# A relational graph layer with normalization and a feed-forward block

A Trainium2 kernel in raw Bass, and a series of changes to it. Each change is traced through the code, then its result is given.

The kernel normalizes `x`, turns the edges into one-hot and weighted-key tiles, and lets PE accumulate a per-relation adjacency in `psA`, block by block and in groups of `HB` blocks. Each group is multiplied with the node features into `G_banks`, and per-tile relation products, degree scaling, layer norm and a feed-forward block follow. Most float32 operands are split into a high and a low part: Scalar writes most of the high parts, Vector or Pool subtracts to get the low parts, and PE sums the products. A count of window violations becomes `flag`, which selects a slower general path. SP streams weights through three `stage` slots, and all ordering between engines is by explicit semaphores such as `hT_b`, `blk_in`, `w_hi` and `split(u)`.

## The inputs

The reference program's inputs, by name, type and shape:

~~~text
x: float32 [625, 512]
src: int32 [20625]
dst: int32 [20625]
edge_type_4: int32 [20625]
edge_weight: float32 [20625]
L0_gnn_W_self: float32 [512, 512]
L0_gnn_b_self: float32 [512]
L0_gnn_W_rel: float32 [4, 512, 512]
L0_gnn_b_rel: float32 [4, 512]
L0_gnn_ln1_g: float32 [512]
L0_gnn_ln1_b: float32 [512]
L0_gnn_ln2_g: float32 [512]
L0_gnn_ln2_b: float32 [512]
L0_gnn_W_ffn1: float32 [512, 1024]
L0_gnn_b_ffn1: float32 [1024]
L0_gnn_W_ffn2: float32 [1024, 512]
L0_gnn_b_ffn2: float32 [512]
~~~

## The kernel

This version passes the check below. Parts that the changes do not touch are left out, as marked.

~~~python
from contextlib import ExitStack
import concourse.bass as bass
from concourse import mybir
F32 = mybir.dt.float32
F32R = mybir.dt.float32r
F16 = mybir.dt.float16
I32 = mybir.dt.int32
ALU = mybir.AluOpType
ACT = mybir.ActivationFunctionType
AX = mybir.AxisListType
P = 128
LO_SCALE = 4096.0
EPS = 1e-5
def gnn_layer(nc, x, src, dst, etype, ew, W_self, b_self, W_rel, b_rel, ln1_g, ln1_b, ln2_g, ln2_b,
              W1, b1, W2, b2, out):
    N, D = x.shape
    E = src.shape[0]
    R = W_rel.shape[0]
    F = W1.shape[1]
    KD = D // P
    KF = F // P
    NT = -(-N // P)
    NP = NT * P
    ROWS = [min(P, N - c * P) for c in range(NT)]
    EK = N // 5
    ET = E // EK
    EG = 3
    EP = ET // EG
    BW = 16
    BC = BW * R
    NB = NP // BW
    HB = 4
    HC = HB * BC
    HD = HB * BW
    NQ = NB // HB
    SL = 6
    RATE = round(EK * N / E)
    LAG, LEAD = 7, 6
    WINDOW = [(max(0, RATE * j - LAG), min(BW, RATE * j + LEAD)) for j in range(SL)]
    WD = max(hi - lo for lo, hi in WINDOW)
    W0 = [min(lo, BW - WD) for lo, _ in WINDOW]
    WK = WD * R
    RING = 2 * SL
    LATE = 2 * HB
    assert EK * ET == E and EG * EP == ET and R * EK <= 512
    UC = 1024
    EARLY = 3
    FG = [(0, 3 * P), (3 * P, NP - 3 * P)]
    base = nc.sbuf_base + (-nc.sbuf_base) % 64
    def sb(name, shape, dt, kb):
        return nc.alloc_sbuf_tensor_at(name, shape, dt, offset=base + int(kb * 1024))
# ... lines 52 to 66 left out
    G_lo = sb("G_lo", [P, KD, R, P], F32R, 135)
    h32 = sb("h32", [P, NT, D], F32, 127)
    hT = [sb("hT0", [P, 2, KD, P], F32R, 56), sb("hT1", [P, 2, KD, P], F32R, 137)]
    h_hi = sb("h_hi", [P, NT, D], F32R, 143)
# ... lines 71 to 82 left out
    ones_r = sb("ones_r", [P, P], F32R, 195.75)
    ones = ones_r[:, :].bitcast(F32)
    key_off = sb("key_off", [P, NB, 4], F32, 196.25)
    SB = 3
    slot = sb("slot", [P, SB, 4, SL], F32, 196.875)
# ... lines 88 to 95 left out
    TF = sb("TF", [EP, 4, EG * EK], F32, 108)
# ... lines 97 to 140 left out
    psA = nc.alloc_psum_tensor("psA", [P, NT, 512], F32)
    psG = nc.alloc_psum_tensor("psG", [P, 2, 512], F32)
    psX = nc.alloc_psum_tensor("psX", [P, 512], F32)
    ctx = ExitStack()
    with ctx:
        def sem(name):
            return ctx.enter_context(nc.semaphore(name))
# ... lines 148 to 239 left out
        U_SELF, U_REL = 2, 2 + 2 * R
# ... lines 241 to 246 left out
        NU = len(units)
        def stage_view(u):
            v = stage[:, u % 3, :]
            return v if U_REL <= u < U_W1 else v.rearrange("p (k n) -> p k n", k=2)
        def ring(b):
            i = b % 2 if b < LATE else (b - LATE) % 3
            if i == 2:
                return onehot_3[:, :, :], wkey_3[:, :, :]
            return onehot[:, i * SL:(i + 1) * SL, :], wkey[:, i * SL:(i + 1) * SL, :]
        def ring_free(eng, b):
            if b >= LATE + 3:
                eng.wait_ge(blk_used, b - 2)
            elif b == LATE + 2:
                eng.wait_ge(*split(U_REL - 1))
                eng.wait_ge(*split(U_REL - 2))
                eng.wait_ge(*split(1))
            elif b >= 2:
                eng.wait_ge(blk_used, b - 1)
        LAST_3 = max(b for b in range(LATE, NB) if (b - LATE) % 3 == 2)
        DVE_UNITS = [1] + list(range(U_REL, U_W1))
        POOL_UNITS = [u for u in range(NU) if u not in DVE_UNITS]
        def split(u):
            if u in DVE_UNITS:
                return w_lo_dve, DVE_UNITS.index(u) + 1
            return w_lo, POOL_UNITS.index(u) + 1
        def f32(ap):
            return ap.bitcast(F32)
        def G_banks(q):
            return (psG if q < NQ - 1 else psA[:, 0:2, :])[:, :, :].rearrange("p b (k n) -> p (b k) n", k=2)
        def U_bank(i):
            return psA[:, (i + 2) % NT, :]
        def self_bank(c):
            return [psX[:, :], psG[:, 1, :]][c % 2]
        def ybank(c):
            return [psG[:, 0, :], psG[:, 1, :], psX[:, :]][c % 3]
        def low_part(eng, u):
            eng.wait_ge(w_hi, u + 1)
            done = split(u)[0]
            eng.tensor_tensor(units[u][2], stage_view(u), f32(units[u][1]), ALU.subtract).then_inc(done, 1)
        def ln1_pool(c):
            g, pool, m = nc.gpsimd, nc.gpsimd, ROWS[c]
            pool.wait_ge(ln1_v, c + 1)
            g.tensor_scalar(ve1[0:m], mv1[0:m, 1:2], EPS, None, ALU.add).then_inc(ln1_s, 1)
            pool.wait_ge(ln1_s, 2 * c + 1)
            g.tensor_tensor(rs1[0:m], ve1[0:m], mhalf[0:m, 0:1], ALU.pow).then_inc(ln1_r, 1)
            pool.wait_ge(xhat_in, c + 1)
            g.tensor_tensor(tbuf[0:m, :], tbuf[0:m, :], g1_bc[0:m, :], ALU.mult).then_inc(ln1_s, 1)
            pool.wait_ge(ln1_s, 2 * c + 2)
            g.tensor_tensor(x1[0:m, c, :], tbuf[0:m, :], b1_bc[0:m, :], ALU.add).then_inc(x1_in, 1)
        def ln1_act(c):
            a, m = nc.scalar, ROWS[c]
            a.wait_ge(ln1_n, c + 1)
            a.activation(tbuf[0:m, :], tbuf[0:m, :], ACT.Identity, scale=rs1[0:m], bias=nm1[0:m]).then_inc(xhat_in, 1)
        def turn_act(c):
            a, m = nc.scalar, ROWS[c]
            a.wait_ge(xT_ps, c + 1)
            a.copy(x1T_hi[:, :, c * P:c * P + m],
                   psX[:, :].rearrange("p (k m) -> p k m", k=KD)[:, :, 0:m]).then_inc(xT_a, 1)
        @block.sync
        def _(sp):
            sp.dma_start(raw[:, 1, :], dst.rearrange("(p e) -> p e", p=EP)).then_inc(dst_in, 16)
            sp.dma_start(raw[:, 2, :], etype.rearrange("(p e) -> p e", p=EP)).then_inc(edges_in, 16)
            for c in range(NT):
                sp.dma_start(h32[0:ROWS[c], c, :], x[c * P:c * P + ROWS[c], :]).then_inc(x_in[c], 16)
            for u in range(NU):
                if u == 3:
                    for buf, vec in ((bself_bc, b_self), (g1_bc, ln1_g), (b1_bc, ln1_b)):
                        row = vec.rearrange("(a d) -> a d", a=1)
                        sp.dma_start(buf[:, :], row.broadcast_to([P, D])).then_inc(consts_in, 16)
                    sp.dma_start(brel_sb[:, :], b_rel).then_inc(consts_in, 16)
                    with nc.allow_non_contiguous_dma("bias by partition"):
                        sp.dma_start(bf1, b1.rearrange("(f p) -> p f", p=P)).then_inc(consts_in, 16)
                if u >= 3:
                    sp.wait_ge(*split(u - 3))
                if u == U_REL:
                    sp.wait_ge(blk_used, LAST_3 + 1)
                sp.dma_start(stage_view(u), units[u][0]).then_inc(stage_in[u % 3], 16)
            sp.wait_ge(W_ps, NT)
            for c in range(NT):
                sp.dma_start(x_again[0:ROWS[c], c, :], x[c * P:c * P + ROWS[c], :]).then_inc(late_in, 16)
            for buf, v in ((g2_bc, ln2_g), (b2_bc, ln2_b), (bf2_bc, b2)):
                sp.dma_start(buf[:, :], v.rearrange("(a d) -> a d", a=1).broadcast_to([P, D])).then_inc(late_in, 16)
            for c in range(NT):
                sp.wait_ge(y_out, c + 1)
                sp.dma_start(out[c * P:c * P + ROWS[c], :], ybuf[0:ROWS[c], c % 2, :]).then_inc(out_done[c % 2], 16)
            for i in range(2):
                sp.wait_ge(out_done[i], 16 * len(range(i, NT, 2)))
        @block.gpsimd
        def _(pool):
            chain = [0]
            def link(ins):
                chain[0] += 1
                ins.then_inc(pchain, 1)
                pool.wait_ge(pchain, chain[0])
            g = nc.gpsimd
            g.iota(iota_blk[:, :], [[BW, NB]], base=0, channel_multiplier=0, allow_small_or_imprecise_dtypes=True)
            g.iota(negt, [[-1, EG]], base=0, channel_multiplier=-EG, allow_small_or_imprecise_dtypes=True)
            g.memset(mhalf, -0.5)
            g.memset(ones[:, :], 1.0).then_inc(blk_iotas, 1)
            g.iota(iota_src[:, :], [[1, NP]], base=0, channel_multiplier=0, allow_small_or_imprecise_dtypes=True)
            for j in range(SL):
                g.iota(iota_win[:, j, :], [[1, WK]], base=W0[j] * R, channel_multiplier=0,
                       allow_small_or_imprecise_dtypes=True)
            link(g.memset(key_off[:, :, :], 0.0))
            g.iota(key_off[:, :, 1], [[BC, NB]], base=0, channel_multiplier=0, allow_small_or_imprecise_dtypes=True)
            link(g.memset(ident[:, :], 0.0))
            g.affine_select(out=ident[:, :], in_=ident[:, :], compare_op=ALU.not_equal, fill=1.0, base=0,
                            pattern=[[-1, P]], channel_multiplier=1)
            g.memset(zeros[:, :], 0.0).then_inc(iotas, 1)
            pool.wait_ge(xstat, 1)
            link(g.tensor_scalar(var_e, mv[:, :, 1], EPS, None, ALU.add))
            g.tensor_tensor(rstd, var_e, mhalf, ALU.pow).then_inc(xrstd, 1)
            low_part(pool, 0)
            pool.wait_ge(consts_in, 16 * 5)
            for c in range(NT):
                m = ROWS[c]
                pool.wait_ge(h_act, c + 1)
                g.tensor_tensor(x1[0:m, c, :], h32[0:m, c, :], bself_bc[0:m, :], ALU.add).then_inc(h_bs, 1)
            for c in range(NT):
                m = ROWS[c]
                pool.wait_ge(h_his, c + 1)
                g.tensor_tensor(h_lo[0:m, c, :], h32[0:m, c, :], f32(h_hi[0:m, c, :]), ALU.subtract).then_inc(h_los, 1)
            for u in range(U_SELF, U_REL):
                if u == U_REL - 2:
                    pool.wait_ge(self_ps, NT)
                low_part(pool, u)
            for c in range(NT):
                ln1_pool(c)
            pool.wait_ge(W_ps, NT)
            for u in range(U_W1, NU):
                low_part(pool, u)
            pool.wait_ge(late_in, 16 * (NT + 3))
            for c in range(NT):
                m = ROWS[c]
                pool.wait_ge(xT_ps, c + 1)
                g.tensor_tensor(x_again[0:m, c, :], x_again[0:m, c, :], b2_bc[0:m, :], ALU.add)
                g.tensor_tensor(x1[0:m, c, :], x1[0:m, c, :], bf2_bc[0:m, :], ALU.add).then_inc(x1b, 1)
            for c in range(NT):
                m, b = ROWS[c], c % 2
                pool.wait_ge(ln2_v, c + 1)
                link(g.tensor_scalar(ve2[0:m, b:b + 1], mv2[0:m, b, 1:2], EPS, None, ALU.add))
                g.tensor_tensor(rs2[0:m, b:b + 1], ve2[0:m, b:b + 1], mhalf[0:m, 0:1], ALU.pow).then_inc(ln2_r, 1)
        @block.scalar
        def _(act):
            a = nc.scalar
            act.dma_start(raw[:, 3, :], ew.bitcast(I32).rearrange("(p e) -> p e", p=EP)).then_inc(edges_in, 16)
            act.dma_start(raw[:, 0, :], src.rearrange("(p e) -> p e", p=EP)).then_inc(edges_in, 16)
            def high_part(u):
                act.wait_ge(stage_in[u % 3], 16 * (u // 3 + 1))
                if u == U_REL:
                    act.wait_ge(blk_used, NB)
                if u == U_W1:
                    act.wait_ge(G_ps, 2 * NQ)
                a.copy(units[u][1], stage_view(u)).then_inc(w_hi, 1)
            act.wait_ge(blk_iotas, 1)
            a.activation(nm1, ones[:, 0:1], ACT.Relu).then_inc(table_in, 1)
            act.wait_ge(edges_in, 16 * 3)
            a.copy(w16[:, :], raw[:, 3, :].bitcast(F32)).then_inc(w_high_in, 1)
# ... lines 405 to 408 left out
            high_part(1)
            act.wait_ge(xnmr, 1)
            def h_of(c):
                m = ROWS[c]
                a.activation(h32[0:m, c, :], h32[0:m, c, :], ACT.Relu, scale=rstd[0:m, c:c + 1],
                             bias=nmr[0:m, c:c + 1]).then_inc(h_act, 1)
            def h_high(c):
                a.copy(h_hi[0:ROWS[c], c, :], h32[0:ROWS[c], c, :]).then_inc(h_his, 1)
            def hT_high(c):
                m = ROWS[c]
                act.wait_ge(hT_ps, c + 1)
                if c >= 2:
                    act.wait_ge(self_ps, c - 1)
                a.copy(hT[c % 2][:, 0, :, 0:m],
                       psG[:, 0, :].rearrange("p (k m) -> p k m", k=KD)[:, :, 0:m]).then_inc(hT_a, 1)
            def onehot_last(b):
                act.wait_ge(gath, b + 1)
                if b == 0:
                    act.wait_ge(iotas, 1)
                ring_free(act, b)
                if b >= 1:
                    act.wait_ge(oh_act, b)
                a.activation(away[0:EK, :], iota_src[0:EK, :], ACT.Abs, scale=-1.0,
                             bias=slot[0:EK, b % SB, 0, SL - 1:SL]).then_inc(away_in, 1)
                act.wait_ge(away_in, b + 1)
                a.activation(ring(b)[0][0:EK, SL - 1, :], away[0:EK, :], ACT.Relu, scale=-1.0,
                             bias=ones[0:EK, 0:1]).then_inc(oh_act, 1)
            h_of(0)
            h_of(1)
# ... lines 438 to 452 left out
            def A_low_weights(q):
                act.wait_ge(A_ps, q + 1)
                if q >= 1:
                    act.wait_ge(AT_b, q)
                a.mul(A32[:, :, :], psA[:, :, HC:2 * HC], 1.0 / LO_SCALE).then_inc(A_lo_ev, 1)
            def A_high(q):
                act.wait_ge(A_ev, q + 1)
                if q >= 2:
                    act.wait_ge(G_ps, 2 * (q - 1))
                a.copy(AT_hi[:, q % 2, :, :], A32[:, :, :]).then_inc(AT_a, 1)
            def G_high(q, banks):
                act.wait_ge(G_ps, 2 * q + banks[-1] + 1)
                if q == 0:
                    act.wait_ge(h_bs, NT)
                    act.wait_ge(h_los, NT)
                    act.wait_ge(self_ps, NT)
                if q % 2 == 0 and q >= 2:
                    act.wait_ge(W_ps, q // 2)
                h, k0, k1 = q % 2, 2 * banks[0], 2 * banks[-1] + 2
                a.copy(G_hi[:, k0:k1, :, h * HD:(h + 1) * HD],
                       G_banks(q)[:, k0:k1, :].rearrange("p k (d r) -> p k r d", r=R)).then_inc(G_a, len(banks))
            A_low_weights(0)
            onehot_last(HB + 1)
# ... lines 476 to 481 left out
            for q in range(NQ):
                b, after, more = HB * (q + 2), q + 1 < NQ, q + 2 < NQ
                if q % 2 == 0:
# ... lines 485 to 492 left out
                    if more:
                        onehot_last(b + 1)
                        onehot_last(b + 2)
                    else:
                        for u in range(U_REL, U_REL + KD - 1):
                            high_part(u)
                else:
                    G_high(q, [0, 1])
                    if more:
# ... lines 502 to 529 left out
        def _(dve):
            v = nc.vector
            chain = [0]
            def link(ins):
                chain[0] += 1
                ins.then_inc(dchain, 1)
                dve.wait_ge(dchain, chain[0])
            def firsts(q):
                return [dve.value_load(f_i32[0:1, HB * q + i:HB * q + i + 1], min_val=0, max_val=ET)
                        for i in range(HB)]
            v.memset(small[:, 0:45], 0.0)
            dve.wait_ge(dst_in, 16)
            dst_t = raw[:, 1, :].rearrange("p (g e) -> p g e", g=EG)
            link(v.tensor_reduce(dmax, dst_t, AX.X, ALU.max))
            dve.wait_ge(blk_iotas, 1)
            blk3 = iota_blk[0:EP, :].unsqueeze(1).broadcast_to([EP, EG, NB])
            dmax3 = dmax.unsqueeze(2).broadcast_to([EP, EG, NB])
            v.tensor_tensor(ind[:, :, :], blk3, dmax3, ALU.is_gt).then_inc(find, 1)
            dve.wait_ge(fcnt, 1)
            v.tensor_copy(f_i32[:, 0:NB], psX[:, 0:NB]).then_inc(first_in, 1)
            v.tensor_copy(fcol[:, :], psX[:, 0:NB]).then_inc(first_in, 1)
            v.memset(fields[:, :, ET:ET + SL], -1.0)
            def row_stats(c):
                dve.wait_ge(x_in[c], 16)
                return v.bn_stats(stats[0:ROWS[c], c, :], h32[0:ROWS[c], c, :])
            dve.wait_ge(edges_in, 16 * 3)
            v.scalar_tensor_tensor(out=TF[:, 1, :], in0=raw[:, 1, :], scalar=float(R), in1=raw[:, 2, :],
                                   op0=ALU.mult, op1=ALU.add)
            row_stats(0)
            dve.wait_ge(w_high_in, 2)
            link(v.tensor_tensor(TF[:, 3, :], raw[:, 3, :].bitcast(F32), TF[:, 2, :], ALU.subtract))
            v.tensor_scalar(TF[:, 3, :], TF[:, 3, :], LO_SCALE, None, ALU.mult).then_inc(efields, 1)
            for c in range(1, NT):
                i = row_stats(c)
            dve.wait_ge(first_in, 1)
            r = firsts(0)
            link(i)
            for c in range(NT):
                i = v.bn_aggr(mv[0:ROWS[c], c, :], stats[0:ROWS[c], c, :])
            i.then_inc(xstat, 1)
            link(v.tensor_reduce(dmin, dst_t, AX.X, ALU.min))
            v.tensor_tensor(from_max[:, :, :], blk3, dmax3, ALU.subtract)
            link(v.tensor_tensor(from_min[:, :, :], blk3, dmin.unsqueeze(2).broadcast_to([EP, EG, NB]), ALU.subtract))
            link(v.scalar_tensor_tensor(out=ov[:, :, :], in0=from_min[:, :, :], scalar=float(-BW), in1=ind[:, :, :],
                                        op0=ALU.is_gt, op1=ALU.is_gt))
# ... lines 575 to 577 left out
            v.scalar_tensor_tensor(out=nmr, in0=mv[:, :, 0], scalar=-1.0, in1=rstd, op0=ALU.mult,
                                   op1=ALU.mult).then_inc(xnmr, 1)
            def pick(b, first):
                if b >= SB:
                    dve.wait_ge(oh_act, b - SB + 1)
                off = key_off[0:EK, b, :].unsqueeze(2).broadcast_to([EK, 4, SL])
                v.tensor_tensor(slot[0:EK, b % SB, :, :], fields[0:EK, :, bass.ds(first, SL)], off,
                                ALU.subtract).then_inc(gath, 1)
            def build(b):
                dve.wait_ge(gath, b + 1)
                f = slot[0:EK, b % SB, :, :]
                v.tensor_tensor(keq[0:EK, b % 2, :, :], iota_win[0:EK, :, :],
                                f[:, 1, :].unsqueeze(2).broadcast_to([EK, SL, WK]), ALU.is_equal).then_inc(keq_in, 1)
                ring_free(dve, b)
                if (b + 1) % HB:
                    pick(b + 1, r[(b + 1) % HB])
                oh, wk = ring(b)
                for j in range(SL - 1):
                    v.tensor_scalar(oh[0:EK, j, :], iota_src[0:EK, :], f[:, 0, j:j + 1], None, ALU.is_equal)
                dve.wait_ge(keq_in, b + 1)
                v.tensor_tensor(wk[0:EK, :, :].rearrange("e s (h n) -> e s h n", h=2),
                                keq[0:EK, b % 2, :, :].unsqueeze(2).broadcast_to([EK, SL, 2, WK]),
                                f[:, 2:4, :].rearrange("e h s -> e s h").unsqueeze(3).broadcast_to([EK, SL, 2, WK]),
                                ALU.mult).then_inc(blk_in, 1)
            def low_A(q):
                dve.wait_ge(AT_a, q + 1)
                if q >= 2:
                    dve.wait_ge(G_ps, 2 * (q - 1))
                v.tensor_tensor(AT_lo[:, q % 2, :, :], A32[:, :, :], f32(AT_hi[:, q % 2, :, :]),
                                ALU.subtract).then_inc(AT_b, 1)
            def evac_A(q):
                dve.wait_ge(A_lo_ev, q + 1)
                v.tensor_tensor(A32[:, :, :], psA[:, :, 0:HC], A32[:, :, :], ALU.add).then_inc(A_ev, 1)
            def evac_G(q, banks):
                h, k0, k1 = q % 2, 2 * banks[0], 2 * banks[-1] + 2
                dve.wait_ge(G_a, 2 * q + banks[-1] + 1)
                v.tensor_tensor(G_lo[:, k0:k1, :, h * HD:(h + 1) * HD],
                                G_banks(q)[:, k0:k1, :].rearrange("p k (d r) -> p k r d", r=R),
                                f32(G_hi[:, k0:k1, :, h * HD:(h + 1) * HD]), ALU.subtract).then_inc(G_b, len(banks))
            def evac_D(q):
                h = q % 2
                dve.wait_ge(D_ps, q + 1)
                v.tensor_tensor(A_diag[0:R, :, :], psX[0:R, 0:HC].rearrange("p (d r) -> p d r", r=R),
                                ident[0:R, 0:R].unsqueeze(1).broadcast_to([R, HD, R]), ALU.mult).then_inc(D_m, 1)
                if q % 2 == 0 and q >= 2:
                    dve.wait_ge(W_ps, q // 2)
                dve.wait_ge(D_m, q + 1)
                v.tensor_reduce(D4[:, h * HD:(h + 1) * HD], A_diag[0:R, :, :], AX.X, ALU.add).then_inc(D_ev, 1)
            def inv_deg(c):
                m = ROWS[c]
                dve.wait_ge(deg_ps, c + 1)
                v.tensor_scalar(rdeg[0:m, c:c + 1], psG[0:m, 0, 0:1], 1.0, None, ALU.max).then_inc(deg_m, 1)
                dve.wait_ge(deg_m, c + 1)
                v.reciprocal(rdeg[0:m, c:c + 1], rdeg[0:m, c:c + 1]).then_inc(deg_ev, 1)
            def ln1_a(c):
                m = ROWS[c]
                dve.wait_ge(W_ps, c + 1)
                dve.wait_ge(deg_ev, c + 1)
                if c >= 1:
                    dve.wait_ge(x1_in, c)
                v.scalar_tensor_tensor(out=tbuf[0:m, :], in0=psX[0:m, :], scalar=rdeg[0:m, c:c + 1],
                                       in1=x1[0:m, c, :], op0=ALU.mult, op1=ALU.add).then_inc(t_out, 1)
                dve.wait_ge(t_out, 2 * c + 1)
                v.bn_stats(st1[0:m], tbuf[0:m, :]).then_inc(t_out, 1)
                dve.wait_ge(t_out, 2 * c + 2)
                v.bn_aggr(mv1[0:m], st1[0:m]).then_inc(ln1_v, 1)
            def ln1_b(c):
                m = ROWS[c]
                dve.wait_ge(ln1_r, c + 1)
                v.scalar_tensor_tensor(out=nm1[0:m], in0=mv1[0:m, 0:1], scalar=-1.0, in1=rs1[0:m],
                                       op0=ALU.mult, op1=ALU.mult).then_inc(ln1_n, 1)
            def turn_low(c):
                m = ROWS[c]
                dve.wait_ge(xT_a, c + 1)
                v.tensor_tensor(x1T_lo[:, :, c * P:c * P + m],
                                psX[:, :].rearrange("p (k m) -> p k m", k=KD)[:, :, 0:m],
                                f32(x1T_hi[:, :, c * P:c * P + m]), ALU.subtract).then_inc(xT_b, 1)
            def general(q):
                with dve.If(flag > 0):
                    dve.wait_ge(blk_used, HB * (q + 1))
                    with dve.Fori(0, ET) as t:
# ... lines 659 to 668 left out
                        i.then_inc(gen_in, 1)
                        dve.wait_ge(gen_used, t + (q * ET + 1))
            def self_low(c):
                m = ROWS[c]
                dve.wait_ge(hT_a, c + 1)
                v.tensor_tensor(hT[c % 2][:, 1, :, 0:m], psG[:, 0, :].rearrange("p (k m) -> p k m", k=KD)[:, :, 0:m],
                                f32(hT[c % 2][:, 0, :, 0:m]), ALU.subtract).then_inc(hT_b, 1)
            def self_add(c):
                m = ROWS[c]
                dve.wait_ge(self_ps, c + 1)
                dve.wait_ge(h_bs, c + 1)
                v.tensor_tensor(x1[0:m, c, :], self_bank(c)[0:m], x1[0:m, c, :], ALU.add).then_inc(self_ev, 1)
            dve.wait_ge(eT, 1)
            for b in range(2):
                i = v.tensor_copy(
                    fields[0:EK, 2 * b:2 * b + 2, 0:ET].rearrange("e f (p g) -> e f g p", g=EG),
                    psA[0:EK, b, 0:2 * ET].rearrange("e (f g p) -> e f g p", f=2, g=EG))
                i.then_inc(turned, 1)
            dve.wait_ge(first_in, 2)
            link(v.tensor_tensor(uu[:, :, :], fcol[0:EP, :].unsqueeze(1).broadcast_to([EP, EG, NB]),
                                 negt.unsqueeze(2).broadcast_to([EP, EG, NB]), ALU.add))
            v.scalar_tensor_tensor(out=miss[:, 0, :, :], in0=uu[:, :, :], scalar=0.5, in1=ov[:, :, :],
                                   op0=ALU.is_gt, op1=ALU.mult)
            v.scalar_tensor_tensor(out=from_max[:, :, :], in0=uu[:, :, :], scalar=float(RATE), in1=from_max[:, :, :],
                                   op0=ALU.mult, op1=ALU.subtract)
            link(v.scalar_tensor_tensor(out=from_min[:, :, :], in0=uu[:, :, :], scalar=float(-RATE),
                                        in1=from_min[:, :, :], op0=ALU.mult, op1=ALU.add))
            v.scalar_tensor_tensor(out=miss[:, 1, :, :], in0=from_max[:, :, :], scalar=LEAD - 0.5, in1=ov[:, :, :],
                                   op0=ALU.is_gt, op1=ALU.mult)
            link(v.scalar_tensor_tensor(out=miss[:, 2, :, :], in0=from_min[:, :, :], scalar=LAG + 0.5, in1=ov[:, :, :],
                                        op0=ALU.is_gt, op1=ALU.mult))
            v.tensor_reduce(vsum, miss[:, :, :, :].rearrange("p a g b -> p (a g b)"), AX.X, ALU.add).then_inc(viol, 1)
            self_low(0)
            low_part(dve, 1)
            dve.wait_ge(iotas, 1)
            dve.wait_ge(turned, 2)
            pick(0, r[0])
            build(0)
            dve.wait_ge(vcnt, 1)
            v.tensor_copy(f_i32[:, NB:NB + 1], psA[:, NT - 1, 0:1]).then_inc(regs_in, 1)
            dve.wait_ge(regs_in, 1)
            flag = dve.value_load(f_i32[0:1, NB:NB + 1], min_val=0, max_val=1 << 20)
            self_low(1)
            build(1)
            self_add(0)
            self_low(2)
            build(2)
            r = firsts(1)
            pick(HB, r[0])
            self_add(1)
            self_low(3)
            build(3)
            self_add(2)
            self_low(4)
            general(0)
            build(HB)
            evac_A(0)
            build(HB + 1)
            following = firsts(2)
            low_A(0)
            build(HB + 2)
            r = following
            pick(2 * HB, r[0])
            build(HB + 3)
            self_add(NT - 2)
            self_add(NT - 1)
# ... lines 735 to 737 left out
            for q in range(NQ):
                c, b = q // 2, HB * (q + 2)
                after, more = q + 1 < NQ, q + 2 < NQ
                if q % 2 == 0:
                    if more:
                        build(b)
                    evac_G(q, [0])
                    evac_A(q + 1)
                    if more:
                        build(b + 1)
                        following = firsts(q + 3)
                    if q >= 2:
# ... lines 750 to 753 left out
                    if more:
                        build(b + 2)
                else:
                    evac_D(q)
                    evac_G(q, [0, 1])
                    if more:
                        build(b)
                        evac_A(q + 1)
                        build(b + 1)
                        if q + 3 < NQ:
                            following = firsts(q + 3)
                        inv_deg(c)
                        low_A(q + 1)
                        build(b + 2)
                        if q + 3 < NQ:
                            r = following
                            pick(HB * (q + 3), r[0])
                        ln1_a(c)
                    elif after:
# ... lines 773 to 801 left out
            for c in range(NT):
# ... lines 803 to 813 left out
                if c >= 2:
                    dve.wait_ge(out_done[b], 16 * (c // 2))
                v.scalar_tensor_tensor(out=ybuf[0:m, b, :], in0=t2buf[0:m, b, :], scalar=rs2[0:m, b:b + 1],
                                       in1=x_again[0:m, c, :], op0=ALU.mult, op1=ALU.add).then_inc(y_out, 1)
        @block.tensor
        def _(pe):
            def mm(o, l, r, start, stop=False):
                return nc.tensor.matmul(o, l, r, start=start, stop=stop, skip_group_check=True)
            pe.wait_ge(blk_iotas, 1)
# ... lines 823 to 825 left out
            i.then_inc(fcnt, 1)
            pe.wait_ge(iotas, 1)
            pe.wait_ge(efields, 1)
            pe.wait_ge(srcs, 1)
# ... lines 830 to 835 left out
            def turn_h(c):
                m = ROWS[c]
                pe.wait_ge(h_act, c + 1)
                if c >= 1:
                    pe.wait_ge(hT_b, c)
                for k in range(KD):
                    i = nc.tensor.transpose(psG[:, 0, k * P:k * P + m], h32[0:m, c, k * P:(k + 1) * P],
                                            ident[0:m, 0:m])
                i.then_inc(hT_ps, 1)
            def self_product(c):
                m = ROWS[c]
                pe.wait_ge(hT_b, c + 1)
                pe.wait_ge(*split(0))
                pe.wait_ge(*split(1))
                if c >= 2:
                    pe.wait_ge(self_ev, c - 1)
                t, o = hT[c % 2], self_bank(c)[0:m]
                for k in range(KD):
                    mm(o, t[:, 0, k, 0:m], wself_hi[:, k, :], k == 0)
                    mm(o, t[:, 1, k, 0:m], wself_hi[:, k, :], False)
                    i = mm(o, t[:, 0, k, 0:m], wself_lo[:, k, :], False, k == KD - 1)
                i.then_inc(self_ps, 1)
            def build(q, blocks):
                for i in blocks:
                    b = HB * q + i
                    pe.wait_ge(blk_in, b + 1)
                    pe.wait_ge(oh_act, b + 1)
                    for j in range(SL):
                        oh, wk = ring(b)
                        lo, hi = WINDOW[j]
                        c0, c1 = (i * BW + lo) * R, (i * BW + hi) * R
                        keys = wk[0:EK, j, :].rearrange("e (h n) -> e h n", h=2)
                        keys = keys[:, :, (lo - W0[j]) * R:(hi - W0[j]) * R]
                        for t in range(NT):
                            o = psA[:, t, :].rearrange("p (h n) -> p h n", h=2)[:, :, c0:c1]
                            last = mm(o, oh[0:EK, j, t * P:(t + 1) * P], keys,
                                      i == 0 and j == 0, i == HB - 1 and j == SL - 1)
                    last.then_inc(blk_used, 1)
            def finish_A(q):
                with pe.If(flag > 0):
                    pe.wait_ge(gen_in, q * ET + 1)
                    general_tile(True).then_inc(gen_used, 1)
                    with pe.Fori(1, ET) as t:
                        pe.wait_ge(gen_in, t + (q * ET + 1))
                        general_tile(False).then_inc(gen_used, 1)
                mm(psA[0:64, NT - 1, 0:2], zeros[:, :], zeros[:, 0:2], False, True).then_inc(A_ps, 1)
            def general_tile(start):
                for t in range(NT):
                    i = mm(psA[:, t, :], onehot[0:EK, 0, t * P:(t + 1) * P], gkey[0:EK], start)
                return i
            def G_hi_A(q, k):
                if 1 <= q < NQ - 1:
                    pe.wait_ge(G_b, 2 * (q - 1) + k // 2 + 1)
                pe.wait_ge(AT_a, q + 1)
                o = G_banks(q)[:, k, :]
                for s in range(NT):
                    m = ROWS[s]
                    mm(o, h_hi[0:m, s, k * P:(k + 1) * P], AT_hi[0:m, q % 2, s, :], k % 2 == 0 and s == 0)
                    mm(o, h_lo[0:m, s, k * P:(k + 1) * P], AT_hi[0:m, q % 2, s, :], False)
            def G_lo_A(q, k):
                pe.wait_ge(AT_b, q + 1)
                o = G_banks(q)[:, k, :]
                for s in range(NT):
                    m = ROWS[s]
                    last = mm(o, h_hi[0:m, s, k * P:(k + 1) * P], AT_lo[0:m, q % 2, s, :], False, s == NT - 1)
                if k % 2 == 1:
                    last.then_inc(G_ps, 1)
            def degrees(q):
                pe.wait_ge(AT_b, q + 1)
                if q >= 1:
                    pe.wait_ge(D_ev, q)
                for s in range(NT):
                    m = ROWS[s]
                    mm(psX[:, 0:HC], ones_r[0:m, :], AT_hi[0:m, q % 2, s, :], s == 0)
                    i = mm(psX[:, 0:HC], ones_r[0:m, :], AT_lo[0:m, q % 2, s, :], False, s == NT - 1)
                i.then_inc(D_ps, 1)
            def turn_x1(c):
                m = ROWS[c]
                pe.wait_ge(x1_in, c + 1)
                for k in range(KD):
                    i = nc.tensor.transpose(psX[:, k * P:k * P + m], x1[0:m, c, k * P:(k + 1) * P], ident[0:m, 0:m])
                i.then_inc(xT_ps, 1)
            def ffn1_hi(i, group, tiles, start):
                g0, n = group
                f, o = i % KF, U_bank(i)[:, 0:n]
                for k in tiles:
                    w = W1_hi[:, k, f * P:(f + 1) * P]
                    mm(o, w, x1T_hi[:, k, g0:g0 + n], start and k == 0)
                    mm(o, w, x1T_lo[:, k, g0:g0 + n], False)
            def rel_product(c):
                m = ROWS[c]
                pe.wait_ge(D_ev, 2 * c + 2)
                mm(psX[0:m, :], D4[:, 0:m], brel_sb[:, :], True)
                pe.wait_ge(G_a, 4 * c + 4)
                for r in range(R):
                    if c == 0:
                        pe.wait_ge(*split(U_SELF + 2 * r + 1))
                    for k in range(KD):
                        mm(psX[0:m, :], G_hi[:, k, r, 0:m], wrel_hi[:, r, k, :], False)
                        mm(psX[0:m, :], G_hi[:, k, r, 0:m], wrel_lo[:, r, k, :], False)
                pe.wait_ge(G_b, 4 * c + 4)
                mm(psG[0:m, 0, 0:1], D4[:, 0:m], ones[0:R, 0:1], True, True).then_inc(deg_ps, 1)
                for r in range(R):
                    for k in range(KD):
                        i = mm(psX[0:m, :], G_lo[:, k, r, 0:m], wrel_hi[:, r, k, :], False,
                               r == R - 1 and k == KD - 1)
                i.then_inc(W_ps, 1)
            turn_h(0)
            turn_h(1)
            pe.wait_ge(viol, 1)
            pe.wait_ge(turned, 2)
            mm(psA[:, NT - 1, 0:1], ones[0:EP, :], vsum, True, True).then_inc(vcnt, 1)
            self_product(0)
            pe.wait_ge(regs_in, 1)
            flag = pe.value_load(f_i32[0:1, NB:NB + 1], min_val=0, max_val=1 << 20)
            for i in range(HB):
                build(0, range(i, i + 1))
                if i + 2 < NT:
                    turn_h(i + 2)
                if i + 1 < HB:
                    self_product(i + 1)
            finish_A(0)
            self_product(NT - 1)
            for q in range(NQ):
                c, after = q // 2, q + 1 < NQ
                pe.wait_ge(A_ev, q + 1)
                if q % 2 == 0:
                    build(q + 1, range(0, 2))
                    if q == 0:
                        pe.wait_ge(h_los, NT)
                    else:
                        pe.wait_ge(deg_ev, c)
                    for k in range(0, 2):
                        G_hi_A(q, k)
                        G_lo_A(q, k)
                    build(q + 1, range(2, 4))
                    finish_A(q + 1)
                    if q == 0:
                        pe.wait_ge(self_ev, NT)
                    for k in range(2, KD):
                        G_hi_A(q, k)
                        G_lo_A(q, k)
                        if k == 2 and q >= 2:
                            turn_x1(c - 1)
                else:
                    if after:
                        build(q + 1, range(0, 1))
                    for k in range(0, 2):
                        G_hi_A(q, k)
                    if after:
                        build(q + 1, range(1, 2))
                    if q >= 3:
                        pe.wait_ge(xT_b, c)
# ... lines 989 to 994 left out
                    if after:
                        build(q + 1, range(2, 4))
                        finish_A(q + 1)
                    else:
                        pe.wait_ge(w_hi, U_REL + KD - 1)
                        for f in range(EARLY):
                            ffn1_hi(f, FG[0], range(0, KD - 1), True)
                    rel_product(c)
            i = 0
            for g in range(len(FG)):
                if g == 1:
                    pe.wait_ge(xT_b, NT)
# ... lines 1007 to 1025 left out
            for c in range(NT):
                m = ROWS[c]
                pe.wait_ge(U_b, KF if c < 3 else 2 * KF)
                if c >= 3:
                    pe.wait_ge(ln2_v, c - 2)
# ... lines 1031 to 1037 left out
_INS = ["x", "src", "dst", "edge_type_4", "edge_weight", "L0_gnn_W_self", "L0_gnn_b_self", "L0_gnn_W_rel",
        "L0_gnn_b_rel", "L0_gnn_ln1_g", "L0_gnn_ln1_b", "L0_gnn_ln2_g", "L0_gnn_ln2_b", "L0_gnn_W_ffn1",
        "L0_gnn_b_ffn1", "L0_gnn_W_ffn2", "L0_gnn_b_ffn2"]
def kernel(**inputs):
# ... lines 1042 to 1046 left out
    for name in _INS:
        a = np.ascontiguousarray(inputs[name])
        arrays[f"in_{name}"] = a
        args.append(nc.dram_tensor(f"in_{name}", a.shape, mybir.dt.from_np(a.dtype), kind="ExternalInput").ap())
    shape = inputs["x"].shape
    args.append(nc.dram_tensor("out_0", shape, F32, kind="ExternalOutput").ap())
# ... lines 1053 to 1056 left out
~~~

## The check

Each version is built for the chip and then run in the instruction-level simulator with its race detector on. The run must end, and the outputs must be finite and agree with the reference within bounds. A version can fail by a data race (a PSUM bank conflict among them), a semaphore race, a deadlock, NaN or inf, wrong values, a read of memory that it has not written, or a refusal by the build. The simulator fills memory that was never written with NaN and refuses most reads of bytes that still belong to an earlier tile.

## Change 1, to the kernel above

This one passes the check and is taken as given; some later changes start from it.

~~~diff
--- before.py
+++ after.py
@@ -22,6 +22,9 @@
     NT = -(-N // P)
     NP = NT * P
     ROWS = [min(P, N - c * P) for c in range(NT)]
+    SPREAD = 16
+    SPANS = [[(0, m)] if m % SPREAD == 0 else [(0, m - m % SPREAD), (m - m % SPREAD, m)] for m in ROWS]
+    LOADED = [16 * len(spans) for spans in SPANS]
     EK = N // 5
     ET = E // EK
     EG = 3
@@ -307,7 +310,8 @@
             sp.dma_start(raw[:, 1, :], dst.rearrange("(p e) -> p e", p=EP)).then_inc(dst_in, 16)
             sp.dma_start(raw[:, 2, :], etype.rearrange("(p e) -> p e", p=EP)).then_inc(edges_in, 16)
             for c in range(NT):
-                sp.dma_start(h32[0:ROWS[c], c, :], x[c * P:c * P + ROWS[c], :]).then_inc(x_in[c], 16)
+                for p0, p1 in SPANS[c]:
+                    sp.dma_start(h32[p0:p1, c, :], x[c * P + p0:c * P + p1, :]).then_inc(x_in[c], 16)
             for u in range(NU):
                 if u == 3:
                     for buf, vec in ((bself_bc, b_self), (g1_bc, ln1_g), (b1_bc, ln1_b)):
@@ -323,14 +327,16 @@
                 sp.dma_start(stage_view(u), units[u][0]).then_inc(stage_in[u % 3], 16)
             sp.wait_ge(W_ps, NT)
             for c in range(NT):
-                sp.dma_start(x_again[0:ROWS[c], c, :], x[c * P:c * P + ROWS[c], :]).then_inc(late_in, 16)
+                for p0, p1 in SPANS[c]:
+                    sp.dma_start(x_again[p0:p1, c, :], x[c * P + p0:c * P + p1, :]).then_inc(late_in, 16)
             for buf, v in ((g2_bc, ln2_g), (b2_bc, ln2_b), (bf2_bc, b2)):
                 sp.dma_start(buf[:, :], v.rearrange("(a d) -> a d", a=1).broadcast_to([P, D])).then_inc(late_in, 16)
             for c in range(NT):
                 sp.wait_ge(y_out, c + 1)
-                sp.dma_start(out[c * P:c * P + ROWS[c], :], ybuf[0:ROWS[c], c % 2, :]).then_inc(out_done[c % 2], 16)
+                for p0, p1 in SPANS[c]:
+                    sp.dma_start(out[c * P + p0:c * P + p1, :], ybuf[p0:p1, c % 2, :]).then_inc(out_done[c % 2], 16)
             for i in range(2):
-                sp.wait_ge(out_done[i], 16 * len(range(i, NT, 2)))
+                sp.wait_ge(out_done[i], sum(LOADED[c] for c in range(i, NT, 2)))
         @block.gpsimd
         def _(pool):
             chain = [0]
@@ -356,6 +362,7 @@
             pool.wait_ge(xstat, 1)
             link(g.tensor_scalar(var_e, mv[:, :, 1], EPS, None, ALU.add))
             g.tensor_tensor(rstd, var_e, mhalf, ALU.pow).then_inc(xrstd, 1)
+            pool.wait_ge(xnmr, 1)
             low_part(pool, 0)
             pool.wait_ge(consts_in, 16 * 5)
             for c in range(NT):
@@ -375,7 +382,7 @@
             pool.wait_ge(W_ps, NT)
             for u in range(U_W1, NU):
                 low_part(pool, u)
-            pool.wait_ge(late_in, 16 * (NT + 3))
+            pool.wait_ge(late_in, sum(LOADED) + 16 * 3)
             for c in range(NT):
                 m = ROWS[c]
                 pool.wait_ge(xT_ps, c + 1)
@@ -550,7 +557,7 @@
             v.tensor_copy(fcol[:, :], psX[:, 0:NB]).then_inc(first_in, 1)
             v.memset(fields[:, :, ET:ET + SL], -1.0)
             def row_stats(c):
-                dve.wait_ge(x_in[c], 16)
+                dve.wait_ge(x_in[c], LOADED[c])
                 return v.bn_stats(stats[0:ROWS[c], c, :], h32[0:ROWS[c], c, :])
             dve.wait_ge(edges_in, 16 * 3)
             v.scalar_tensor_tensor(out=TF[:, 1, :], in0=raw[:, 1, :], scalar=float(R), in1=raw[:, 2, :],
@@ -684,6 +691,13 @@
                     fields[0:EK, 2 * b:2 * b + 2, 0:ET].rearrange("e f (p g) -> e f g p", g=EG),
                     psA[0:EK, b, 0:2 * ET].rearrange("e (f g p) -> e f g p", f=2, g=EG))
                 i.then_inc(turned, 1)
+            self_low(0)
+            low_part(dve, 1)
+            dve.wait_ge(iotas, 1)
+            dve.wait_ge(turned, 2)
+            pick(0, r[0])
+            build(0)
+            self_low(1)
             dve.wait_ge(first_in, 2)
             link(v.tensor_tensor(uu[:, :, :], fcol[0:EP, :].unsqueeze(1).broadcast_to([EP, EG, NB]),
                                  negt.unsqueeze(2).broadcast_to([EP, EG, NB]), ALU.add))
@@ -698,17 +712,10 @@
             link(v.scalar_tensor_tensor(out=miss[:, 2, :, :], in0=from_min[:, :, :], scalar=LAG + 0.5, in1=ov[:, :, :],
                                         op0=ALU.is_gt, op1=ALU.mult))
             v.tensor_reduce(vsum, miss[:, :, :, :].rearrange("p a g b -> p (a g b)"), AX.X, ALU.add).then_inc(viol, 1)
-            self_low(0)
-            low_part(dve, 1)
-            dve.wait_ge(iotas, 1)
-            dve.wait_ge(turned, 2)
-            pick(0, r[0])
-            build(0)
             dve.wait_ge(vcnt, 1)
-            v.tensor_copy(f_i32[:, NB:NB + 1], psA[:, NT - 1, 0:1]).then_inc(regs_in, 1)
+            v.tensor_copy(f_i32[:, NB:NB + 1], psG[:, 0, 0:1]).then_inc(regs_in, 1)
             dve.wait_ge(regs_in, 1)
             flag = dve.value_load(f_i32[0:1, NB:NB + 1], min_val=0, max_val=1 << 20)
-            self_low(1)
             build(1)
             self_add(0)
             self_low(2)
@@ -942,14 +949,15 @@
                 i.then_inc(W_ps, 1)
             turn_h(0)
             turn_h(1)
-            pe.wait_ge(viol, 1)
-            pe.wait_ge(turned, 2)
-            mm(psA[:, NT - 1, 0:1], ones[0:EP, :], vsum, True, True).then_inc(vcnt, 1)
             self_product(0)
-            pe.wait_ge(regs_in, 1)
-            flag = pe.value_load(f_i32[0:1, NB:NB + 1], min_val=0, max_val=1 << 20)
             for i in range(HB):
                 build(0, range(i, i + 1))
+                if i == 0:
+                    pe.wait_ge(viol, 1)
+                    pe.wait_ge(hT_b, 2)
+                    mm(psG[:, 0, 0:1], ones[0:EP, :], vsum, True, True).then_inc(vcnt, 1)
+                    pe.wait_ge(regs_in, 1)
+                    flag = pe.value_load(f_i32[0:1, NB:NB + 1], min_val=0, max_val=1 << 20)
                 if i + 2 < NT:
                     turn_h(i + 2)
                 if i + 1 < HB:
~~~

## Change 2, on top of change 1

~~~diff
--- before.py
+++ after.py
@@ -362,7 +362,6 @@
             pool.wait_ge(xstat, 1)
             link(g.tensor_scalar(var_e, mv[:, :, 1], EPS, None, ALU.add))
             g.tensor_tensor(rstd, var_e, mhalf, ALU.pow).then_inc(xrstd, 1)
-            pool.wait_ge(xnmr, 1)
             low_part(pool, 0)
             pool.wait_ge(consts_in, 16 * 5)
             for c in range(NT):
~~~

The change removes Pool's wait on `xnmr` between the `rstd` instruction and `low_part(pool, 0)`. Two things are to be checked: whether the Vector instructions up to `xnmr` touch no bytes that `low_part(pool, 0)` writes, and whether the wait on `w_hi` inside `low_part` is enough to order its reads of `stage` and of the high part of unit 0.

Pool is past `xstat`, posted by the last `bn_aggr`. From there to `xnmr` Vector's printed instructions write `dmin`, `from_max`, `from_min`, `ov` and `nmr`. `low_part(pool, 0)` writes only `units[0][2]`, the low weights that `self_product` takes behind `split(0)`. `from_max` and `from_min` are rewritten ahead of `viol`, and `self_product(1)` reads `wself_lo` after PE's `viol` wait, so these cannot share bytes. None of the five outputs is an operand of Pool's instruction by name, the kernel above runs both sides without this wait and passes, which rules out shared bytes, and Pool reads no `nmr`.

`high_part` waits for `stage_in[u % 3]`, copies the slot into `units[u][1]` and posts `w_hi`. `low_part(pool, 0)` waits for `w_hi` at 1, so both the load of slot 0 and the copy of unit 0 precede its reads. SP refills slot 0 for unit 3 only after `sp.wait_ge(*split(0))`, which is `w_lo` at 1, posted by this same instruction when it ends.

The reader of `nmr` is `h_of` on Scalar, which keeps `act.wait_ge(xnmr, 1)`, and Pool's later reads of `h32` keep their waits on `h_act` and `h_his`.

Verdict: it passes the check.

Result: the version passed the check.

## Change 3, on top of change 1

~~~diff
--- before.py
+++ after.py
@@ -382,7 +382,7 @@
             pool.wait_ge(W_ps, NT)
             for u in range(U_W1, NU):
                 low_part(pool, u)
-            pool.wait_ge(late_in, sum(LOADED) + 16 * 3)
+            pool.wait_ge(late_in, 16 * (NT + 3))
             for c in range(NT):
                 m = ROWS[c]
                 pool.wait_ge(xT_ps, c + 1)
~~~

The change sets Pool's wait on `late_in` to `16 * (NT + 3)` in place of `sum(LOADED) + 16 * 3`, while the `x_again` loads stay split by `SPANS`. Two things are to be checked: whether that threshold is reached only when every transfer counted on `late_in` has landed, and whether Pool's reads of `x_again`, `b2_bc` and `bf2_bc` are ordered after the loads that write them.

`x_again` is loaded by one DMA per span, and three more DMAs load `g2_bc`, `b2_bc` and `bf2_bc`. Each posts 16 on `late_in`. `NT` is 5, since `self_low` runs to tile 4. Tiles 0 to 3 have 128 rows and one span; the last, with `N - 4 * P` rows, is the tile that the two-span branch of `SPANS` serves. With two spans there, nine DMAs post 144, and Pool now waits for `16 * (NT + 3)`, which is 128.

SP issues all nine behind `sp.wait_ge(W_ps, NT)` with no wait between them. The Trainium skill, "DMA: Bandwidth & Descriptors", states that completion is not first-in first-out per issuing engine. So 128 can be made up while any one transfer, the first or the last, is still missing.

Pool then reads `x_again[0:m, c, :]`, `b2_bc` and `bf2_bc`. Its other wait, `pool.wait_ge(xT_ps, c + 1)`, follows PE's transposes and says nothing of these loads. The reads are not ordered after the missing transfer, and the wait is a semaphore race.

Verdict: it fails with a semaphore race.

Result: the version failed with a semaphore race.

~~~text
SemaphoreRace: Pool (I-305) waits for semaphore $111 late_in >= 128, which can be met by SP (I-166) (incremented it to 16), SP (I-167) (incremented it to 32), SP (I-168) (incremented it to 48), SP (I-169) (incremented it to 64), SP (I-170) (incremented it to 80), SP (I-171) (incremented it to 96), SP (I-172) (incremented it to 112), SP (I-173) (incremented it to 128) and also by SP (I-167) (incremented it to 32), SP (I-168) (incremented it to 48), SP (I-169) (incremented it to 64), SP (I-170) (incremented it to 80), SP (I-171) (incremented it to 96), SP (I-172) (incremented it to 112), SP (I-173) (incremented it to 128), SP (I-174) (incremented it to 144): on hardware the wait may pass after either.
~~~

## Change 4, to the kernel above

This one passes the check and is taken as given; a later change starts from it.

~~~diff
--- before.py
+++ after.py
@@ -22,6 +22,9 @@
     NT = -(-N // P)
     NP = NT * P
     ROWS = [min(P, N - c * P) for c in range(NT)]
+    SPREAD = 16
+    SPANS = [[(0, m)] if m % SPREAD == 0 else [(0, m - m % SPREAD), (m - m % SPREAD, m)] for m in ROWS]
+    LOADED = [16 * len(spans) for spans in SPANS]
     EK = N // 5
     ET = E // EK
     EG = 3
~~~

## Change 5, on top of change 4

~~~diff
--- before.py
+++ after.py
@@ -310,7 +310,8 @@
             sp.dma_start(raw[:, 1, :], dst.rearrange("(p e) -> p e", p=EP)).then_inc(dst_in, 16)
             sp.dma_start(raw[:, 2, :], etype.rearrange("(p e) -> p e", p=EP)).then_inc(edges_in, 16)
             for c in range(NT):
-                sp.dma_start(h32[0:ROWS[c], c, :], x[c * P:c * P + ROWS[c], :]).then_inc(x_in[c], 16)
+                for p0, p1 in SPANS[c]:
+                    sp.dma_start(h32[p0:p1, c, :], x[c * P + p0:c * P + p1, :]).then_inc(x_in[c], 16)
             for u in range(NU):
                 if u == 3:
                     for buf, vec in ((bself_bc, b_self), (g1_bc, ln1_g), (b1_bc, ln1_b)):
@@ -331,9 +332,10 @@
                 sp.dma_start(buf[:, :], v.rearrange("(a d) -> a d", a=1).broadcast_to([P, D])).then_inc(late_in, 16)
             for c in range(NT):
                 sp.wait_ge(y_out, c + 1)
-                sp.dma_start(out[c * P:c * P + ROWS[c], :], ybuf[0:ROWS[c], c % 2, :]).then_inc(out_done[c % 2], 16)
+                for p0, p1 in SPANS[c]:
+                    sp.dma_start(out[c * P + p0:c * P + p1, :], ybuf[p0:p1, c % 2, :]).then_inc(out_done[c % 2], 16)
             for i in range(2):
-                sp.wait_ge(out_done[i], 16 * len(range(i, NT, 2)))
+                sp.wait_ge(out_done[i], sum(LOADED[c] for c in range(i, NT, 2)))
         @block.gpsimd
         def _(pool):
             chain = [0]
@@ -553,7 +555,7 @@
             v.tensor_copy(fcol[:, :], psX[:, 0:NB]).then_inc(first_in, 1)
             v.memset(fields[:, :, ET:ET + SL], -1.0)
             def row_stats(c):
-                dve.wait_ge(x_in[c], 16)
+                dve.wait_ge(x_in[c], LOADED[c])
                 return v.bn_stats(stats[0:ROWS[c], c, :], h32[0:ROWS[c], c, :])
             dve.wait_ge(edges_in, 16 * 3)
             v.scalar_tensor_tensor(out=TF[:, 1, :], in0=raw[:, 1, :], scalar=float(R), in1=raw[:, 2, :],
@@ -687,6 +689,13 @@
                     fields[0:EK, 2 * b:2 * b + 2, 0:ET].rearrange("e f (p g) -> e f g p", g=EG),
                     psA[0:EK, b, 0:2 * ET].rearrange("e (f g p) -> e f g p", f=2, g=EG))
                 i.then_inc(turned, 1)
+            self_low(0)
+            low_part(dve, 1)
+            dve.wait_ge(iotas, 1)
+            dve.wait_ge(turned, 2)
+            pick(0, r[0])
+            build(0)
+            self_low(1)
             dve.wait_ge(first_in, 2)
             link(v.tensor_tensor(uu[:, :, :], fcol[0:EP, :].unsqueeze(1).broadcast_to([EP, EG, NB]),
                                  negt.unsqueeze(2).broadcast_to([EP, EG, NB]), ALU.add))
~~~

The change splits the `h32` loads and `out` stores by `SPANS`, and inserts Vector calls from `self_low(0)` through `build(0)` and `self_low(1)` before the `uu` computation, keeping the later calls. Two things are to be checked: whether `hT_b`, `w_lo_dve`, `gath`, `keq_in` and `blk_in` still count what their waiters assume, and whether each write of `slot` and `hT` follows the last read of the old contents.

Vector now makes each of these calls twice. The repeated `self_low(0)` and `self_low(1)` bring `hT_b` to 4 with two tiles done, and the repeated `build(0)` brings `blk_in` to 2 with block 1 unbuilt. The first `low_part(dve, 1)` already brings `w_lo_dve` to 1, which is `split(1)`.

The repeated `self_low(0)` rewrites `hT[0][:, 1, :, 0:m]` from `psG` bank 0, which holds tile 1 by then, with no wait on `self_ps`. That is a fault too, but it takes PE's `self_product(0)` to read those bytes, behind `viol` and the `vcnt` matmul. Vector goes straight on to the repeated `low_part(dve, 1)`.

That call reads `stage[:, 1, :]`. SP loads unit 4 into the same slot, since `4 % 3` is 1, as soon as `sp.wait_ge(*split(1))` passes, and the first call satisfied it. The repeated call waits only for `w_hi` at 2, which stands for the first fill of the slot. Nothing orders its read against the second fill, which takes `stage_in[1]` to 32, so read and load race.

Verdict: it fails with a data race.

Result: the version failed with a data race.

~~~text
RaceCondition: Single-core race (core 0)
READ(stage_74) without proper synchronization with prior op WRITE(stage_74) that updates stage_in1 to 32, but this READ only waited on stage_in1 >= 16. The prior op is SDMA packets on HWDGE queue of SP (qSPDynamicHW) engines 0,1,2,3,4,5,6,7,8,9,10,11,12,13,14,15 (#17 on engine 0).
Prior Instruction I-137 :  SP DMACopy wait:S[w_lo_dve]>=1 out=[dt.float32@stage_74_set+1024:[[3072, 128], [512, 2], [1, 512]]] in=[dt.float32@in_L0_gnn_W_rel_set+262144:[[512, 128], [65536, 2], [1, 512]]] queue=qSPDynamicHW mode=Copy oob_is_err=True cce_op=AluOpType.bypass single_packet=False ant_dge_precooked=True  update:S[stage_in1]+=16
[cut]
~~~

## Change 6, on top of change 1

~~~diff
--- before.py
+++ after.py
@@ -557,7 +557,7 @@
             v.tensor_copy(fcol[:, :], psX[:, 0:NB]).then_inc(first_in, 1)
             v.memset(fields[:, :, ET:ET + SL], -1.0)
             def row_stats(c):
-                dve.wait_ge(x_in[c], LOADED[c])
+                dve.wait_ge(x_in[c], 16)
                 return v.bn_stats(stats[0:ROWS[c], c, :], h32[0:ROWS[c], c, :])
             dve.wait_ge(edges_in, 16 * 3)
             v.scalar_tensor_tensor(out=TF[:, 1, :], in0=raw[:, 1, :], scalar=float(R), in1=raw[:, 2, :],
~~~

The change makes `row_stats` wait for 16 on `x_in[c]` in place of `LOADED[c]`, while the `h32` loads stay split by `SPANS`. Two things are to be checked: whether `x_in[c]` at 16 means that all `ROWS[c]` rows of `h32` have landed for every `c`, and whether the later reads and in-place writes of `h32` in `h_of` are ordered after both spans.

`SPANS[c]` has two entries where `ROWS[c]` is not a multiple of 16. `NT` is 5, since `self_low` runs to tile 4; tiles 0 to 3 have 128 rows and one span, and the last tile is the one the split serves. Its two DMAs each post 16 on `x_in[4]`, 32 in all, and SP issues them back to back. `row_stats(4)` reads all `ROWS[4]` rows of `h32` once the count is 16.

The Trainium skill, "DMA: Bandwidth & Descriptors", states that such a DMA's increments come from up to 16 engines separately, and that with k engines the sequencer writes 16 - k at once. The short span has fewer than 16 rows, so with two rows or more it uses fewer than 16 engines. The count of 16 can be reached by either DMA, or by a mix of both, with rows still missing.

`h_of(4)` waits for `xnmr`, which comes after `xstat` and `row_stats(4)`. No other printed line waits on `x_in`. The wait is a semaphore race.

Verdict: it fails with a semaphore race.

Result: the version failed with a semaphore race.

~~~text
SemaphoreRace: DVE (I-848) waits for semaphore $106 x_in4 >= 16, which can be met by SP (I-124) (incremented it to 16) and also by SP (I-125) (incremented it to 32): on hardware the wait may pass after either.
~~~
